# A change to a kernel

A Trainium2 kernel in raw Bass. Each change is traced through the code before it is run; then its result is given, and at the end why.

## The inputs

From the reference program:

~~~python
kernel_name = 'mk_adaln_ffn_d1_seqx_r2_c5e9a0'
~~~

The reference program's inputs, by name, type and shape:

~~~text
x: float32 [8, 512, 2048]
itok_B_6_15: int32 [8]
L0_cond_base_weight: float32 [2048, 2048]
L0_cond_base_bias: float32 [2048]
L0_cond_lora_A_w: float32 [32, 16, 2048]
L0_cond_lora_B_w: float32 [32, 2048, 16]
L0_ffn_Wq: float32 [64, 2048]
L0_ffn_Wr: float32 [48, 64]
L0_ffn_aux_keys: float32 [512, 64]
L0_ffn_aux_values: float32 [512, 2048]
L0_ffn_Wvd: float32 [128, 2048]
L0_ffn_Wvu: float32 [2048, 128]
L0_ffn_Wu1: float32 [512, 2048]
L0_ffn_bu1: float32 [512]
L0_ffn_Wu2: float32 [1, 512]
L0_ffn_bu2: float32 [1]
L0_ffn_gate_w1: float32 []
L0_ffn_gate_bias: float32 []
L0_ffn_log_rel: float32 [512]
~~~

## The kernel

This version passes the check below. Parts that the changes do not touch are left out, as marked.

~~~python
import concourse.bass as bass
from concourse import mybir
from contextlib import ExitStack
P = 128
D = 2048
KT = D // P
NB = 8
S = 512
TT = S // P
RANK = 16
KL = 6 * RANK
BOT = 64
RDIM = 48
SLOTS = 512
VB = 128
FU = D // 4
FT = FU // P
NTOK = NB * S
HT = KT // 2
WT = HT * P
NPAIR = NB // 2
NPROD = 7
PAIR = NPROD * HT
TILES = NPAIR * PAIR
NX = 12
NXR = 8
NW = 3
NWR = 3
NST = 3
NBANK = 4
SENTINEL = -3.0e38
MASKED = -1.0e30
M1, M2, M6, M7, M4, M5, M3 = range(NPROD)
H_PRODUCTS = (M2, M4, M5, M3)
# ... lines 35 to 54 left out
):
    f32 = mybir.dt.float32
    f32r = mybir.dt.float32r
    ALU = mybir.AluOpType
    ACT = mybir.ActivationFunctionType
    AX = mybir.AxisListType
    ADD, SUB, MULT = ALU.add, ALU.subtract, ALU.mult
    h_dram = nc.dram_tensor("h_dram", (NB, KT, P, S), f32, kind="Internal").ap()
    s2_dram = nc.dram_tensor("s2_dram", (HT, P, S), f32, kind="Internal").ap()
    t_dram = nc.dram_tensor("t_dram", (4, HT, P, WT), f32, kind="Internal").ap()
    T1, T2, T3, T4 = range(4)
    ctx = ExitStack()
    with ctx:
        def sem(name):
            return ctx.enter_context(nc.semaphore(name))
        def wait(eng, semaphore, value):
            if value > 0:
                eng.wait_ge(semaphore, value)
        place = [(nc.sbuf_base + 63) // 64 * 64]
        def at(offset, name, shape, dt=f32):
            return nc.alloc_sbuf_tensor_at(name, shape, dt, offset=offset, align_bytes=64)
        def size(shape):
            n = 4
            for d in shape[1:]:
                n *= d
            return (n + 63) // 64 * 64
        def sb(name, shape, dt=f32):
            here = place[0]
            place[0] += size(shape)
            return at(here, name, shape, dt)
        def region(n):
            here = place[0]
            place[0] += n
            return here
        K = 1024
# ... lines 90 to 129 left out
        v_t = at(at_v, "v_t", [P, HT, S])
# ... lines 131 to 173 left out
        bank = [ctx.enter_context(nc.psum_tensor(f"bank{i}", [P, 512], f32)) for i in range(8)]
# ... lines 175 to 181 left out
        consts = sem("consts")
# ... lines 183 to 192 left out
        s1_ready = sem("s1_ready")
        s2_ready = sem("s2_ready")
        s3_ready = sem("s3_ready")
        s4_ready = sem("s4_ready")
# ... lines 197 to 208 left out
        h_ready = sem("h_ready")
# ... lines 210 to 273 left out
        TOPK_STEPS = 5
        GATE_STEPS = 8
        def tile_of(g):
            return g // PAIR, g // HT % NPROD, g % HT
        def h_index(p, q, o):
            return (p * 4 + H_PRODUCTS.index(q)) * HT + o
        def h_place(p, q, o):
            return {M2: (2 * p, o), M4: (2 * p + 1, o), M5: (2 * p + 1, HT + o), M3: (2 * p, HT + o)}[q]
        def x_index(p, q, k):
            return (p * NPROD + q) * HT + k
        def x_hi(i):
            return xop[:, i % NX, 0, :]
        def x_lo(i):
            return xop[:, i % NX, 1, :]
        PREP_AT = {1: (0,), 2: (1,), 3: (2,), 5: (3,), 7: (4, 5, 6, 7)}
# ... lines 289 to 306 left out
        W_PLACE = {(kind, g): n for n, (_, _, kind, g) in enumerate(entries)}
        def w_raw(kind, g):
            return wraw[:, W_PLACE[kind, g] % NWR, :]
        def wait_w(eng, kind, g):
            n = W_PLACE[kind, g]
            eng.wait_ge(w_in[n % NWR], 16 * (n // NWR + 1))
        def is_stored(n):
            kind, g = entries[n][2:4]
            return kind == "t4" or kind == "tile" and g < PAIR and tile_of(g)[1] in (M7, M5)
        def wait_stored(eng, kind, g):
            n = W_PLACE[kind, g]
            eng.wait_ge(t_out[n % NWR], 16 * sum(is_stored(i) for i in range(n % NWR, n + 1, NWR)))
        def wait_all_stored(eng):
            for place in range(NWR):
                eng.wait_ge(t_out[place], 16 * sum(is_stored(i) for i in range(place, len(entries), NWR)))
        def t_count(what, o):
            base = {"t1": 0, "t2": HT}
            if what in base:
                return base[what] + o + 1
            order = [("t4", i, T4_AT + i) for i in range(HT)] + [("t3", i, T3_AT + i) for i in range(HT)] \
                + [("t1b", i, T1B_AT + i) for i in range(HT)]
            order.sort(key=lambda e: (e[2], e[0] != "t3"))
            return 2 * HT + [e[0:2] for e in order].index((what, o)) + 1
# ... lines 330 to 345 left out
        X_PLACE = {e: n for n, e in enumerate(x_entries)}
        OPERAND = {"x11": M1, "x12": M2, "x22s": M6, "x22": M4, "x22b": M5, "x12s": M3}
        SOURCE = {M1: "x11", M2: "x12", M6: "x22s", M4: "x22", M5: "x22b", M3: "x12s"}
        def x_raw(name, p, k):
            return xraw[:, X_PLACE[name, p, k] % NXR, :]
        def wait_x(eng, name, p, k):
            n = X_PLACE[name, p, k]
            eng.wait_ge(xr_in[n % NXR], 16 * (n // NXR + 1))
        def wait_x_used(eng, i):
            n, k = i // HT, i % HT
            if k == HT - 1:
                eng.wait_ge(main_done, (n + 1) * HT)
            else:
                eng.wait_ge(x_used, n * (HT - 1) + k + 1)
        def prepared(p, q):
            return (p, q + 1) if q < M3 else (p + 1, M1)
        B_SPLIT = {(M1, 5): 0, (M2, 2): 1, (M7, 6): 2, (M4, 2): 3, (M4, 6): 4, (M5, 2): 5, (M5, 6): 6, (M3, 2): 7}
        def b_place(p, j):
            return ((2 * p, 0), (2 * p, 1), (2 * p + 1, 0), (2 * p + 1, 1),
                    (2 * p + 1, 2), (2 * p + 1, 3), (2 * p, 2), (2 * p, 3))[j]
        def b_chunk(p, q, o):
            return 8 * p + 2 * H_PRODUCTS.index(q) + o // 4
        SEGMENT = {M2: 0, M4: 1, M5: 1, M3: 2}
        STATS_AT = {(M6, 1): 0, (M3, 2): 1, (M1, 2): 2}
        VALUES_AT = {PAIR + M6 * HT + i: i for i in range(KT)}
        ROWS = NB + 2
        STEPS = NB * KT
        SCORE_AT = {1: 0, 4: 1, 7: 2, 10: 3}
        TURN_AT = {3: 0, 6: 1, 9: 2, 12: 3}
        Z_AT = {7: 0, 13: 1}
        AUX_LAG = 2 * KT - 1
        NAUX = NB * KT
        def aux_bank_of(a):
            return aux_bank if a < (NB - 1) * KT + 1 else bank[a % 4]
        def aux_of(step):
            a = step - AUX_LAG
            return a if 0 <= a < NAUX else None
        block = ctx.enter_context(nc.Block())
        @block.sync
        def _(sp):
            def adapter(b):
                return sp.value_load(ids_sb[0:1, bass.ds(b, 1)], min_val=0, max_val=lora_a.shape[0] - 1)
            def load_w(n):
                when, _, kind, g = entries[n]
                if n >= NWR:
                    _, _, old, og = entries[n - NWR]
                    if old == "tile":
# ... lines 393 to 396 left out
                        if p == 0 and q in (M7, M5):
                            wait_stored(sp, "tile", og)
                    elif old == "t2":
                        sp.wait_ge(t_ready, t_count("t2", og % HT))
# ... lines 401 to 435 left out
            def load_x(n):
                name, p, k = x_entries[n]
                if n >= NXR:
# ... lines 439 to 441 left out
                    if old in ("a11", "a21") or (old == "x11" and op > 0):
                        sp.wait_ge(s3_ready, HT * op + ok + 1)
                    if old == "x22s":
                        sp.wait_ge(s2_out[ok], 16 * (op + 1))
                    if old == "b21":
                        sp.wait_ge(s1_ready, HT * op + ok + 1)
                    if old == "s2":
                        sp.wait_ge(s4_ready, HT * op + ok + 1)
                into, done = xraw[:, n % NXR, :], xr_in[n % NXR]
                if name == "s2":
# ... lines 452 to 457 left out
            def load_a(p):
                wait(sp, al_ready, p)
                for i in range(2):
                    sp.dma_start(a_raw[:, i, :, :], lora_a[adapter(2 * p + i)]).then_inc(a_in, 16)
            def load_b(p, j):
                b, c = b_place(p, j)
                wait(sp, bl_ready, 8 * p + j)
                which = adapter(b)
                for r in range(6):
                    sp.dma_start(b_raw[r * RANK:(r + 1) * RANK, :], lora_b[which, c]).then_inc(b_in, 16)
            def load_t(o):
                sp.dma_start(t_res[:, o, :], w[HT + o, :, 0:WT]).then_inc(tb_in[o], 16)
# ... lines 470 to 543 left out
            def load_h(m):
                c, k = m // KT, m % KT
                if m < 4:
                    sp.wait_ge(v_ready, HT * NPAIR)
                    sp.wait_ge(h_ready, h_index(NPAIR - 1, M5, HT - 1) + 1)
                wait(sp, hl_ready, m - 3)
                if k == 0 and c % 2 == 0:
                    done = 4 * HT * (c // 2 + 1)
                    for i in range(NST):
                        sp.wait_ge(h_out[i], 16 * ((done - i + NST - 1) // NST))
                sp.dma_start(hraw[:, m % 4, :], h_dram[c, k]).then_inc(hr_in[m % 4], 16)
            def load_r(a):
                b, o = a // KT, a % KT
                if a == 0:
                    sp.wait_ge(main_done, TILES)
                    sp.wait_ge(wl_ready, TILES)
                wait(sp, r_ready, a - 3)
                sp.dma_start(r_x[:, a % 4, :], x[b, o]).then_inc(rx_in[a % 4], 16)
                wait(sp, out_ready, a - 3)
                sp.dma_start(r_h[:, a % 4, :], h_dram[b, o]).then_inc(rh_in[a % 4], 16)
# ... lines 564 to 574 left out
        def _(pool):
            filled = ((ones[:], 1.0), (ident[:], 0.0), (a_sp[:].bitcast(f32), 0.0))
            for i, (tile, value) in enumerate(filled):
                wait(pool, consts, i)
                pool.memset(tile, value).then_inc(consts, 1)
            pool.wait_ge(consts, 3)
            pool.affine_select(out=ident[:], in_=ident[:], compare_op=ALU.not_equal, fill=1.0, base=0,
                               pattern=[[-1, P]], channel_multiplier=1).then_inc(consts, 1)
            def make_t1(o):
                wait_w(pool, "tile", o)
                pool.wait_ge(tb_in[o], 16)
                pool.tensor_tensor(t_res[:, o, :], t_res[:, o, :], w_raw("tile", o), SUB).then_inc(t_ready, 1)
            def make_t2(o):
                g = M2 * HT + o
                wait_w(pool, "t2", g)
                pool.wait_ge(t_ready, t_count("t1", o))
                pool.tensor_tensor(t_res[:, o, :], w_raw("t2", g), t_res[:, o, :], SUB).then_inc(t_ready, 1)
            def make_t4(o):
                g = M6 * HT + o
                wait_w(pool, "t4", g)
                pool.wait_ge(t_ready, t_count("t2", o))
                pool.tensor_tensor(w_raw("t4", g), w_raw("t4", g), t_res[:, o, :], SUB).then_inc(t_ready, 1)
            def make_t3(o):
                g = M7 * HT + o
                wait_w(pool, "tile", g)
                pool.wait_ge(t_ready, t_count("t2", o))
                pool.tensor_tensor(w_raw("tile", g), w_raw("tile", g), t_res[:, o, :], SUB).then_inc(t_ready, 1)
            def make_t1_again(o):
                g = M5 * HT + o
                wait_w(pool, "tile", g)
                pool.wait_ge(t_ready, t_count("t2", o))
                pool.tensor_tensor(w_raw("tile", g), w_raw("tile", g), t_res[:, o, :], SUB).then_inc(t_ready, 1)
            def make_s3(p, k):
                first = "a11" if p == 0 else "x11"
                wait_x(pool, first, p, k)
                wait_x(pool, "a21", p, k)
                if p > 0:
                    pool.wait_ge(h_ready, h_index(p - 1, M5, k) + 1)
                pool.tensor_tensor(v_t[:, k, :], x_raw("a21", p, k), x_raw(first, p, k), SUB).then_inc(s3_ready, 1)
            def make_s2(p, k):
                wait_x(pool, "x22s", p, k)
                pool.wait_ge(s3_ready, HT * p + k + 1)
                tile = x_raw("x22s", p, k)
                pool.tensor_tensor(tile, tile, v_t[:, k, :], ADD).then_inc(s2_ready, 1)
            def make_s1(p, k):
                wait_x(pool, "b21", p, k)
                wait_x(pool, "x22b", p, k)
                tile = x_raw("x22b", p, k)
                pool.tensor_tensor(tile, tile, x_raw("b21", p, k), ADD).then_inc(s1_ready, 1)
            def make_s4(p, k):
                wait_x(pool, "x12s", p, k)
                wait_x(pool, "s2", p, k)
                tile = x_raw("x12s", p, k)
                pool.tensor_tensor(tile, tile, x_raw("s2", p, k), SUB).then_inc(s4_ready, 1)
            for g in range(TILES):
                p, q, o = tile_of(g)
                if p == 0 and q == M1:
                    if o == 0:
                        make_t1(0)
                    if o < HT - 1:
                        make_t1(o + 1)
                    make_s3(0, o)
                if p == 0 and q == M2:
                    make_t2(o)
                if p == 0 and 0 <= g - T3_AT < HT:
                    make_t3(g - T3_AT)
                if p == 0 and q == M6:
                    make_t4(o)
                if p == 0 and 0 <= g - T1B_AT < HT:
                    make_t1_again(g - T1B_AT)
                if q == M2:
                    make_s2(p, o)
                if q == M4:
                    make_s1(p, o)
                if q == M5:
                    make_s4(p, o)
                if q == M3 and p < NPAIR - 1:
                    make_s3(p + 1, o)
                if g == PAIR + M2 * HT:
                    pool.wait_ge(t_ready, t_count("t1b", HT - 1))
                    pool.wait_ge(t2_out, 16 * HT)
                    pool.wait_ge(s2_ready, HT + 1)
                    pool.memset(g_b[BOT:P, :].bitcast(f32), 0.0).then_inc(consts, 1)
                    pool.wait_ge(consts, 5)
                    pool.memset(k_b[BOT:P, :].bitcast(f32), 0.0).then_inc(consts, 1)
                    pool.wait_ge(consts, 6)
            wait_x_used(pool, x_index(NPAIR - 1, M3, HT - 1))
            pool.wait_ge(s4_ready, HT * NPAIR)
            pool.memset(qb[BOT:P, :].bitcast(f32), 1.0).then_inc(qb_ready, 1)
            pool.wait_ge(qb_ready, 1)
            for a in range(NAUX):
                pool.wait_ge(rx_in[a % 4], 16 * (a // 4 + 1))
                pool.wait_ge(rh_in[a % 4], 16 * (a // 4 + 1))
                pool.tensor_tensor(r_h[:, a % 4, :], r_h[:, a % 4, :], r_x[:, a % 4, :], ADD).then_inc(r_ready, 1)
        @block.scalar
        def _(act):
            def to_hi(dst, src):
                return act.activation(dst, src, ACT.Copy)
            def keep_m1(g):
                p, q, o = tile_of(g)
                act.wait_ge(main_done, g + 1)
                if p > 0:
                    act.wait_ge(h_ready, h_index(p - 1, M3, o) + 1)
                act.activation(u_t[:, o, :], main_ps[g % NBANK][:], ACT.Copy).then_inc(m1_kept, 1)
            def split_w_hi(g):
                p, q, o = tile_of(g)
                wait(act, main_done, g - NW + 1)
                if p == 0 and q == M6:
                    act.wait_ge(t_ready, t_count("t2", o))
                    src = t_res[:, o, :]
                else:
                    wait_w(act, "tile", g)
                    if p == 0 and q == M7:
                        act.wait_ge(t_ready, t_count("t3", o))
                    if p == 0 and q == M5:
                        act.wait_ge(t_ready, t_count("t1b", o))
                    src = w_raw("tile", g)
                to_hi(wsp[:, g % NW, 0, :], src).then_inc(wh_ready, 1)
                if p == 0 and q == M6:
                    act.dma_start(t_dram[T2, o], src).then_inc(t2_out, 16)
                if p == 0 and q == M7:
                    act.dma_start(t_dram[T3, o], src).then_inc(t_out[W_PLACE["tile", g] % NWR], 16)
                if p == 0 and q == M5:
                    act.dma_start(t_dram[T1, o], src).then_inc(t_out[W_PLACE["tile", g] % NWR], 16)
            def store_t4(o):
                act.wait_ge(t_ready, t_count("t4", o))
                act.dma_start(t_dram[T4, o], w_raw("t4", M6 * HT + o))\
                    .then_inc(t_out[W_PLACE["t4", M6 * HT + o] % NWR], 16)
            def split_a_hi(p):
                act.wait_ge(a_in, 32 * (p + 1))
                wait(act, lora2_done, p)
                to_hi(a_sp[:, :, 0, 0:RANK], a_raw[:, 0, :, :])
                to_hi(a_sp[:, 0:HT, 1, 0:RANK], a_raw[:, 1, 0:HT, :])
                to_hi(a_sp[:, :, 3, 0:RANK], a_raw[:, 1, :, :]).then_inc(ah_ready, 1)
            def split_b_hi(p, j):
                act.wait_ge(b_in, 6 * 16 * (8 * p + j + 1))
                wait(act, lb_done, (8 * p + j - 1) * 4)
                to_hi(b_sp[:, j % 2, :], b_raw[:]).then_inc(bh_ready, 1)
            def split_x_hi(p, q, k):
# ... lines 714 to 716 left out
                if q == M7:
                    act.wait_ge(s3_ready, HT * p + k + 1)
                    src = v_t[:, k, :]
                else:
                    wait_x(act, SOURCE[q], p, k)
                    if q == M6:
                        act.wait_ge(s2_ready, HT * p + k + 1)
                    if q == M5:
                        act.wait_ge(s1_ready, HT * p + k + 1)
                    if q == M3:
                        act.wait_ge(s4_ready, HT * p + k + 1)
                    src = x_raw(SOURCE[q], p, k)
                to_hi(x_hi(i), src).then_inc(xh_ready, 1)
                if q == M6:
                    if p > 0:
                        act.wait_ge(s4_ready, HT * (p - 1) + k + 1)
                    act.dma_start(s2_dram[k], src).then_inc(s2_out[k], 16)
            def ax1_hi(p):
                act.wait_ge(lora1_done, p + 1)
                wait(act, lb_done, 4 * HT * p)
                act.activation(ax1[0:32, :], lora_ps[0:32, :], ACT.Copy)
                act.activation(ax1[64:96, :], lora_ps[0:32, :], ACT.Copy).then_inc(ax1h_ready, 1)
            def ax2_hi(p):
                act.wait_ge(lora2_done, p + 1)
                act.activation(ax2[32:64, :], lora_ps[32:64, :], ACT.Copy)
                act.activation(ax2[64:96, :], lora_ps[32:64, :], ACT.Copy).then_inc(ax2h_ready, 1)
            def square_and_store(g):
                p, q, o = tile_of(g)
                n = h_index(p, q, o)
                b, of = h_place(p, q, o)
                act.wait_ge(h_ready, n + 1)
                act.dma_start(h_dram[b, of], stage[:, n % NST, 0, :]).then_inc(h_out[n % NST], 16)
                act.activation(stage[:, n % NST, 1, :], stage[:, n % NST, 0, :], ACT.Square).then_inc(sq_ready, 1)
            def values_copy():
                act.wait_ge(vslice_used, KT)
                act.activation(vw_sb[:], set_a[:], ACT.Copy).then_inc(setup_act, 1)
            def values_hi():
                act.wait_ge(setup_pe, 1)
                to_hi(v_sp[:, 0, :, :], set_b[:].rearrange("p (s v) -> p s v", s=TT)).then_inc(setup_act, 1)
            def router_keys_copy():
                act.wait_ge(setup_pe, 2)
                act.activation(rk_sb[:], set_a[0:RDIM, :], ACT.Copy).then_inc(setup_act, 1)
            def router_factor_copy():
                act.wait_ge(setup_pe, 3)
                act.activation(fac[0:BOT, :], set_b[0:BOT, :], ACT.Copy, scale=float(RDIM) ** -0.5)\
                    .then_inc(setup_act, 1)
                act.wait_ge(setup_act, 4)
                to_hi(g_a[0:BOT, :], fac[0:BOT, :])
                to_hi(g_a[BOT:P, :], fac[0:BOT, :])
                to_hi(g_b[BOT:BOT + 1, :], fac[BOT:BOT + 1, :])
                to_hi(g_b[96:97, :], fac[96:97, :]).then_inc(setup_act, 1)
            def keys_hi():
                act.wait_ge(setup_dve, 2)
                act.activation(fac[0:BOT, :], keys_sb[:], ACT.Copy, scale=float(BOT) ** -0.5).then_inc(setup_act, 1)
                act.wait_ge(setup_act, 6)
                to_hi(k_a[0:BOT, :], fac[0:BOT, :])
                to_hi(k_a[BOT:P, :], fac[0:BOT, :])
                to_hi(k_b[BOT:BOT + 1, :], fac[BOT:BOT + 1, :])
                to_hi(k_b[96:97, :], fac[96:97, :]).then_inc(setup_act, 1)
                act.wait_ge(small_in, 96)
                act.activation(gb_half[:], gb_sb[:], ACT.Copy, scale=0.5)
                act.activation(gw_half[:], gw_sb[:], ACT.Copy, scale=0.5)
                act.activation(bu2_half[:], bu2_sb[:], ACT.Copy, scale=0.5)
            def split_wu_hi(j):
                wait_w(act, "wu", j)
                raw = w_raw("wu", j).rearrange("p (k f) -> p k f", k=2)
                for i in range(2):
                    k = 2 * j + i
                    if k == 0:
                        act.wait_ge(setup_dve, 3)
                    if k == 5:
                        wait_x_used(act, x_index(NPAIR - 1, M3, 0) - 1)
                    if k == 9:
                        act.wait_ge(xl_ready, NPROD * HT * NPAIR)
                    if k >= 13:
                        wait_x_used(act, x_index(NPAIR - 1, M3, 0) + k - 13)
                    to_hi(wu[k][:, 0, :], raw[:, i, :]).then_inc(wuh_ready, 1)
            def split_wq_hi():
                wait_w(act, "wq", 0)
                act.wait_ge(lora2_done, NPAIR)
                to_hi(wq_sp[:, :, 0:BOT], w_raw("wq", 0).rearrange("p (k f) -> p k f", k=KT)).then_inc(wqh_ready, 1)
            def split_wvu_hi(j):
                wait_w(act, "wvu", j)
                act.wait_ge(h_ready, 4 * HT * NPAIR)
                to_hi(wvu_sp[:, 0, j * WT:(j + 1) * WT], w_raw("wvu", j)).then_inc(vuh_ready, 1)
            act.wait_ge(consts, 1)
            act.activation(nmax[:], ones[:, 0:1], ACT.Copy)
            split_x_hi(0, M1, 0)
            split_w_hi(0)
            split_x_hi(0, M1, 1)
            split_x_hi(0, M1, 2)
            act.wait_ge(consts, 3)
            split_a_hi(0)
            for k in range(3, HT):
                split_x_hi(0, M1, k)
            split_w_hi(1)
            for g in range(TILES):
                p, q, o = tile_of(g)
                if (q, o) == (M2, 1):
                    ax1_hi(p)
                if (q, o) == (M4, 1):
                    ax2_hi(p)
                if g > 0 and tile_of(g - 1)[1] == M1:
# ... lines 820 to 824 left out
                if (q, o) in B_SPLIT:
                    split_b_hi(p, B_SPLIT[q, o])
                if q == M3 and o == 4 and p < NPAIR - 1:
                    split_a_hi(p + 1)
                pp, pq = prepared(p, q)
                if pp < NPAIR:
                    for k in PREP_AT.get(o, ()):
                        split_x_hi(pp, pq, k)
# ... lines 833 to 853 left out
            def h_hi(m):
                act.wait_ge(hr_in[m % 4], 16 * (m // 4 + 1))
                wait(act, h_used, m - 1)
                if m < 2:
                    act.wait_ge(h_ready, h_index(NPAIR - 1, M5, HT - 1) + 1)
                to_hi(h_sp[:, m % 2, 0, :], hraw[:, m % 4, :]).then_inc(hh_ready, 1)
            def gelus(c):
                wait(act, acc_step, c * FT)
                if c == 0:
                    act.wait_ge(sum_ready, 4 * HT * NPAIR)
                    for i in range(NST):
                        act.wait_ge(h_out[i], 16 * ((4 * HT * NPAIR - i + NST - 1) // NST))
                for m in range(FT):
                    act.wait_ge(u_done, FT * c + m + 1)
                    act.activation(gact[:, m, :], u_ps[m][:], ACT.Gelu_apprx_tanh,
                                   bias=bu1_sb[:, m:m + 1]).then_inc(gelu_ready, 1)
            def query_copy(b):
                act.wait_ge(h_used, (b + 1) * KT)
                wait(act, wgt_ready, b * TT)
                wait(act, wt_done, b * TT)
                if b == 0:
                    wait_x_used(act, x_index(NPAIR - 1, M3, HT - 1))
                act.activation(att[0:BOT, :], q_ps[BOT:P, :], ACT.Copy).then_inc(qt_ready, 1)
            def query_hi(b):
                act.wait_ge(qf_ready, b + 1)
                wait(act, at_done, b * TT)
                act.activation(qa[0:BOT, :], rep[0:BOT, :], ACT.Copy).then_inc(qh_ready, 1)
                act.activation(qb[0:BOT, :], rep[0:BOT, :], ACT.Copy).then_inc(qh_ready, 1)
            def exp_tile(i):
                act.wait_ge(topk, TOPK_STEPS * (i + 1))
                act.activation(att[:], att[:], ACT.Exp, bias=nmax[:], accum_out=esum[:]).then_inc(exp_ready, 1)
            def wt_hi(i):
                b, t = i // TT, i % TT
                act.wait_ge(wt_done, i + 1)
                if t % 2 == 0:
                    wait(act, z_done, b * (TT // 2) + t // 2)
                to_hi(wt_sp[:, 0, :, t % 2, :], wz_ps[:].rearrange("p (s t) -> p s t", s=TT)).then_inc(wth_ready, 1)
            def z_hi(b, half):
                act.wait_ge(z_done, b * (TT // 2) + half + 1)
                wait(act, aux_done, (b - 1) * KT)
                to_hi(z_sp[:, b % 2, 0, half * 2 * P:(half + 1) * 2 * P], wz_ps[:, 0:2 * P]).then_inc(zh_ready, 1)
            def store_out(a):
                act.wait_ge(out_ready, a + 1)
                act.dma_start(out[a // KT, a % KT], o_st[:, a % 4, :]).then_inc(out_in[a % 4], 16)
# ... lines 898 to 930 left out
        def _(dve):
            def lo(dst, src, hi):
                return dve.tensor_tensor(dst, src, hi.bitcast(f32), SUB)
            def split_w_lo(g):
                p, q, o = tile_of(g)
                dve.wait_ge(wh_ready, g + 1)
                src = t_res[:, o, :] if p == 0 and q == M6 else w_raw("tile", g)
                lo(wsp[:, g % NW, 1, :], src, wsp[:, g % NW, 0, :]).then_inc(wl_ready, 1)
            def split_a_lo(p):
                dve.wait_ge(ah_ready, p + 1)
                lo(a_sp[:, :, 0, RANK:], a_raw[:, 0, :, :], a_sp[:, :, 0, 0:RANK])
                lo(a_sp[:, 0:HT, 1, RANK:], a_raw[:, 1, 0:HT, :], a_sp[:, 0:HT, 1, 0:RANK])
                lo(a_sp[:, :, 3, RANK:], a_raw[:, 1, :, :], a_sp[:, :, 3, 0:RANK]).then_inc(al_ready, 1)
            def split_b_lo(p, j):
                dve.wait_ge(bh_ready, 8 * p + j + 1)
                lo(b_sp[64:KL, j % 2, :], b_raw[64:KL, :], b_sp[64:KL, j % 2, :]).then_inc(bl_ready, 1)
            def split_x_lo(p, q, k):
                i = x_index(p, q, k)
                dve.wait_ge(xh_ready, i + 1)
                src = v_t[:, k, :] if q == M7 else x_raw(SOURCE[q], p, k)
                lo(x_lo(i), src, x_hi(i)).then_inc(xl_ready, 1)
            def ax1_lo(p):
                dve.wait_ge(ax1h_ready, p + 1)
                lo(ax1[32:64, :], lora_ps[0:32, :], ax1[0:32, :]).then_inc(ax1_ready, 1)
            def ax2_lo(p):
                dve.wait_ge(ax2h_ready, p + 1)
                lo(ax2[0:32, :], lora_ps[32:64, :], ax2[32:64, :]).then_inc(ax2_ready, 1)
            def combine(g):
                p, q, o = tile_of(g)
                ps = main_ps[g % NBANK][:]
                if q == M6:
                    dve.wait_ge(main_done, g + 1)
                    dve.wait_ge(h_ready, h_index(p, M2, o) + 1)
                    dve.tensor_tensor(u_t[:, o, :], ps, u_t[:, o, :], ADD).then_inc(u_ready, 1)
                if q == M7:
                    dve.wait_ge(main_done, g + 1)
                    dve.wait_ge(u_ready, HT * p + o + 1)
                    dve.wait_ge(xl_ready, x_index(p, M7, o) + 1)
                    dve.wait_ge(s2_ready, HT * p + o + 1)
                    dve.tensor_tensor(v_t[:, o, :], ps, u_t[:, o, :], ADD).then_inc(v_ready, 1)
                if q == M5:
                    dve.wait_ge(main_done, g + 1)
                    dve.wait_ge(u_ready, HT * p + o + 1)
                    dve.tensor_tensor(u_t[:, o, :], ps, u_t[:, o, :], ADD).then_inc(u4_ready, 1)
            def finish(g):
                p, q, o = tile_of(g)
                n = h_index(p, q, o)
                b, of = h_place(p, q, o)
                dve.wait_ge(lb_done, n + 1)
                if q == M2:
                    dve.wait_ge(m1_kept, HT * p + o + 1)
                    rest = u_t[:, o, :]
                elif q == M3:
                    dve.wait_ge(u4_ready, HT * p + o + 1)
                    rest = u_t[:, o, :]
                else:
                    dve.wait_ge(v_ready, HT * p + o + 1)
                    rest = v_t[:, o, :]
                wait(dve, h_out[n % NST], 16 * (n // NST))
                wait(dve, sum_ready, n - NST + 1)
                if n == 0:
                    dve.wait_ge(small_in, 96)
                dve.scalar_tensor_tensor(stage[:, n % NST, 0, :], main_ps[g % NBANK][:], bias_sb[:, of:of + 1], rest,
                                         ADD, ADD).then_inc(h_ready, 1)
            def add_sums(g):
                p, q, o = tile_of(g)
                n = h_index(p, q, o)
                seg = 3 * p + SEGMENT[q]
                into = sums[:, seg % 2, :, :]
                dve.wait_ge(sq_ready, n + 1)
                if o == 0 and q != M5:
                    wait(dve, stats_done, seg - 1)
                    dve.tensor_copy(into, stage[:, n % NST, :, :]).then_inc(sum_ready, 1)
                else:
                    dve.wait_ge(sum_ready, n)
                    dve.tensor_tensor(into, into, stage[:, n % NST, :, :], ADD).then_inc(sum_ready, 1)
            def copy_stats(seg):
                p, s = seg // 3, seg % 3
                dve.wait_ge(stats_done, seg + 1)
                dst = stats[:, 2 * p + (s == 1), :, :]
                src = stat_ps.rearrange("p (a t) -> p a t", a=2)
                if s < 2:
                    dve.tensor_copy(dst, src).then_inc(stats_ready, 1)
                else:
                    dve.wait_ge(stats_ready, seg - 1)
                    dve.tensor_tensor(dst, src, dst, ADD).then_inc(stats_ready, 1)
            def values_lo():
                dve.wait_ge(setup_act, 2)
                lo(v_sp[:, 1, :, :], set_b[:].rearrange("p (s v) -> p s v", s=TT), v_sp[:, 0, :, :])\
                    .then_inc(setup_dve, 1)
            def factors_lo():
                dve.wait_ge(setup_act, 5)
                dve.wait_ge(consts, 6)
                lo(g_b[0:BOT, :], fac[0:BOT, :], g_a[0:BOT, :])
                lo(g_b[96:97, :], fac[96:97, :], g_b[96:97, :]).then_inc(setup_dve, 1)
            def keys_lo():
                dve.wait_ge(setup_act, 7)
                lo(k_b[0:BOT, :], fac[0:BOT, :], k_a[0:BOT, :])
                lo(k_b[96:97, :], fac[96:97, :], k_b[96:97, :]).then_inc(setup_dve, 1)
            def split_wu_lo(j):
                raw = w_raw("wu", j).rearrange("p (k f) -> p k f", k=2)
                for i in range(2):
                    k = 2 * j + i
                    dve.wait_ge(wuh_ready, k + 1)
                    lo(wu[k][:, 1, :], raw[:, i, :], wu[k][:, 0, :]).then_inc(wul_ready, 1)
            def split_wq_lo():
                dve.wait_ge(wqh_ready, 1)
                lo(wq_sp[:, :, BOT:], w_raw("wq", 0).rearrange("p (k f) -> p k f", k=KT), wq_sp[:, :, 0:BOT])\
                    .then_inc(wql_ready, 1)
            def split_wvu_lo(j):
                dve.wait_ge(vuh_ready, j + 1)
                f = slice(j * WT, (j + 1) * WT)
                lo(wvu_sp[:, 1, f], w_raw("wvu", j), wvu_sp[:, 0, f]).then_inc(vul_ready, 1)
            split_x_lo(0, M1, 0)
            split_w_lo(0)
            split_x_lo(0, M1, 1)
            split_x_lo(0, M1, 2)
            split_a_lo(0)
            for k in range(3, HT):
                split_x_lo(0, M1, k)
            split_w_lo(1)
            for g in range(TILES):
                p, q, o = tile_of(g)
                if (q, o) == (M2, 1):
                    ax1_lo(p)
                if (q, o) == (M4, 1):
                    ax2_lo(p)
                if g > 0:
                    combine(g - 1)
                if g > 1 and tile_of(g - 2)[1] in H_PRODUCTS:
                    add_sums(g - 2)
                if g + 2 < TILES:
                    split_w_lo(g + 2)
                if (q, o) in B_SPLIT:
                    split_b_lo(p, B_SPLIT[q, o])
                if q == M3 and o == 4 and p < NPAIR - 1:
                    split_a_lo(p + 1)
                pp, pq = prepared(p, q)
                if pp < NPAIR:
                    for k in PREP_AT.get(o, ()):
                        split_x_lo(pp, pq, k)
                if (q, o - 1) in STATS_AT:
                    seg = 3 * p + STATS_AT[q, o - 1] - (3 if q == M1 else 0)
                    if seg >= 0:
                        copy_stats(seg)
                if g == PAIR + M4 * HT + 1:
                    values_lo()
                if g == PAIR + M4 * HT + 7:
                    factors_lo()
                if g == PAIR + M5 * HT + 1:
                    keys_lo()
                if p == NPAIR - 1 and q == M3:
                    if o < 6:
                        split_wu_lo(o)
                    elif o == 6:
                        split_wq_lo()
                    else:
                        split_wu_lo(6)
                if g > 0 and tile_of(g - 1)[1] in H_PRODUCTS:
                    finish(g - 1)
            add_sums(TILES - 2)
            finish(TILES - 1)
            split_wu_lo(7)
            def carry():
                dve.memset(carrier[:], 0.0)
            def h_lo(m):
                dve.wait_ge(hh_ready, m + 1)
                lo(h_sp[:, m % 2, 1, :], hraw[:, m % 4, :], h_sp[:, m % 2, 0, :]).then_inc(hl_ready, 1)
            def query_sum(b):
                dve.wait_ge(qt_ready, b + 1)
                dve.tensor_tensor(rep[0:BOT, :], q_ps[0:BOT, :], att[0:BOT, :], ADD).then_inc(qf_ready, 1)
                dve.wait_ge(qh_ready, 2 * b + 1)
                dve.wait_ge(qf_ready, b + 1)
                wait(dve, at_done, b * TT)
                lo(qa[BOT:P, :], rep[0:BOT, :], qa[0:BOT, :]).then_inc(qab_ready, 1)
            def selected(i):
                dve.wait_ge(sc_done, i + 1)
                dve.wait_ge(qab_ready, i // TT + 1)
                dve.wait_ge(qh_ready, 2 * (i // TT) + 2)
                carry()
                dve.max(top8[:], s_ps[:]).then_inc(topk, 1)
                dve.wait_ge(topk, TOPK_STEPS * i + 1)
                carry()
                dve.match_replace(rep[:], top8[:], s_ps[:], SENTINEL).then_inc(topk, 1)
                dve.wait_ge(topk, TOPK_STEPS * i + 2)
                dve.tensor_scalar(rep[:], rep[:], SENTINEL, MASKED, ALU.not_equal, MULT).then_inc(topk, 1)
            def masked(i):
                dve.wait_ge(topk, TOPK_STEPS * i + 3)
                dve.wait_ge(at_done, i + 1)
                wait(dve, wt_done, i)
                dve.tensor_tensor(att[:], s_ps[:], rep[:], ADD).then_inc(topk, 1)
                dve.wait_ge(topk, TOPK_STEPS * i + 4)
                dve.tensor_reduce(nmax[:], att[:], AX.X, ALU.max, negate=True).then_inc(topk, 1)
            def normalise(i):
                b, t = i // TT, i % TT
                dve.wait_ge(exp_ready, i + 1)
                dve.reciprocal(rsum[:], esum[:]).then_inc(rsum_ready, 1)
                dve.wait_ge(rsum_ready, i + 1)
                dve.wait_ge(gate_step, GATE_STEPS * (b + 1))
                dve.tensor_scalar(att[:], att[:], rsum[:], gt[:, b % 2, t:t + 1], MULT, MULT).then_inc(wgt_ready, 1)
            def wt_lo(i):
                t = i % TT
                dve.wait_ge(wth_ready, i + 1)
                lo(wt_sp[:, 1, :, t % 2, :], wz_ps[:].rearrange("p (s t) -> p s t", s=TT), wt_sp[:, 0, :, t % 2, :])\
                    .then_inc(wtl_ready, 1)
            def z_lo(b, half):
                f = slice(half * 2 * P, (half + 1) * 2 * P)
                dve.wait_ge(zh_ready, b * (TT // 2) + half + 1)
                lo(z_sp[:, b % 2, 1, f], wz_ps[:, 0:2 * P], z_sp[:, b % 2, 0, f]).then_inc(zl_ready, 1)
            def variances():
                dve.wait_ge(stats_ready, 3 * NPAIR)
                dve.tensor_scalar(mean_t[:], stats[:, :, 0, :], 1.0 / D, None, MULT).then_inc(mstep, 1)
                dve.wait_ge(mstep, 1)
                dve.tensor_tensor(mean_t[:], mean_t[:], mean_t[:], MULT).then_inc(mstep, 1)
                dve.wait_ge(mstep, 2)
                dve.scalar_tensor_tensor(var_t[:], stats[:, :, 1, :], 1.0 / D, mean_t[:], MULT, SUB).then_inc(mstep, 1)
                dve.wait_ge(mstep, 3)
                dve.tensor_scalar(var_t[:], var_t[:], 0.0, None, ALU.max).then_inc(mstep, 1)
            def sum_of_logs():
                dve.wait_ge(ln_ready, 1)
                dve.tensor_reduce(rowsum[:], norm_t[:].rearrange("p b t -> p (b t)"), AX.X, ADD).then_inc(mstep, 1)
            def mean_of_logs():
                dve.wait_ge(mean_done, 1)
                dve.tensor_scalar(inv_t[:], mean_ps, 1.0 / NTOK, 1e-6, MULT, ADD).then_inc(mstep, 1)
                dve.wait_ge(mstep, 6)
                dve.reciprocal(inv_t[:], inv_t[:]).then_inc(mstep, 1)
                dve.wait_ge(mstep, 7)
                dve.tensor_scalar(norm_t[:], norm_t[:], inv_t[:], 0.5, MULT, MULT).then_inc(mstep, 1)
            def gelu_sum(c):
                wait(dve, learned_done, c)
                for m in range(FT):
                    dve.wait_ge(gelu_ready, c * FT + m + 1)
                    if m == 0:
                        dve.tensor_scalar(acc[:], gact[:, 0, :], wu2_sb[:, 0:1], None, MULT).then_inc(acc_step, 1)
                    else:
                        dve.wait_ge(acc_step, c * FT + m)
                        dve.scalar_tensor_tensor(acc[:], gact[:, m, :], wu2_sb[:, m:m + 1], acc[:], MULT, ADD)\
                            .then_inc(acc_step, 1)
            def gate(c):
                step = GATE_STEPS * c
                g = gt[:, c % 2, :]
                dve.wait_ge(tanh_ready, 2 * c + 1)
                dve.tensor_scalar(un[:], sg[:], 1.25, 1.25, MULT, ADD).then_inc(gate_step, 1)
                dve.wait_ge(gate_step, step + 1)
                dve.wait_ge(mstep, 8)
                dve.tensor_tensor(un[:], un[:], norm_t[:, c, :], ADD).then_inc(gate_step, 1)
                dve.wait_ge(gate_step, step + 2)
                dve.tensor_scalar(un[:], un[:], 0.0, 5.0, ALU.max, ALU.min).then_inc(gate_step, 1)
                dve.wait_ge(gate_step, step + 3)
                dve.tensor_scalar(un[:], un[:], 0.5, 1.0 / 1.5, SUB, MULT).then_inc(gate_step, 1)
                dve.wait_ge(gate_step, step + 4)
                dve.tensor_scalar(un[:], un[:], 0.0, 1.0, ALU.max, ALU.min).then_inc(gate_step, 1)
                dve.wait_ge(tanh_ready, 2 * c + 2)
                dve.tensor_scalar(g, g, 0.5, 0.5, MULT, ADD).then_inc(gate_step, 1)
                dve.wait_ge(gate_step, step + 6)
                dve.tensor_scalar(keep[:], g, 0.05, None, ALU.is_ge).then_inc(gate_step, 1)
                dve.wait_ge(gate_step, step + 7)
                dve.tensor_tensor(g, g, keep[:], MULT).then_inc(gate_step, 1)
            def add_out(a):
                dve.wait_ge(aux_done, a + 1)
                dve.wait_ge(r_ready, a + 1)
                wait(dve, out_in[a % 4], 16 * (a // 4))
                dve.tensor_tensor(o_st[:, a % 4, :], aux_bank_of(a)[:], r_h[:, a % 4, :], ADD).then_inc(out_ready, 1)
            for step in range(ROWS * KT):
                c, k = step // KT, step % KT
# ... lines 1196 to 1230 left out
        def _(pe):
# ... lines 1232 to 1260 left out
            def stats_pass(seg):
                p, s = seg // 3, seg % 3
                pe.wait_ge(sum_ready, 4 * HT * p + (HT, 3 * HT, 4 * HT)[s])
                wait(pe, stats_ready, seg)
                for i in range(2):
                    for t in range(TT):
                        last = pe.matmul(stat_ps[:, i * TT + t:i * TT + t + 1], sums[:, seg % 2, i, t * P:(t + 1) * P],
                                         ones[:, 0:1], start=True, stop=True)
                last.then_inc(stats_done, 1)
            def values_pass(i):
                if i == 0:
                    pe.wait_ge(wvd_in, 16)
                pe.wait_ge(values_ready[i % 2], 16 * (i // 2 + 1))
                pe.matmul(set_a[:], wvd_sb[:, i, :], values_in[:, i % 2, :], start=(i == 0), stop=(i == KT - 1))\
                    .then_inc(vslice_used, 1)
            def values_turned():
                pe.wait_ge(setup_act, 1)
                for s in range(TT):
                    last = pe.transpose(set_b[:, s * P:(s + 1) * P], vw_sb[:, s * P:(s + 1) * P], ident[:])
                last.then_inc(setup_pe, 1)
            def router_keys():
                pe.wait_ge(keys_in, 80)
                pe.matmul(set_a[0:RDIM, :], wrt_sb[:], keys_sb[:], start=True, stop=True).then_inc(setup_pe, 1)
            def router_factor():
                pe.wait_ge(setup_act, 3)
                pe.wait_ge(setup_dve, 1)
                pe.matmul(set_b[0:BOT, :], wr_sb[:], rk_sb[:], start=True, stop=True).then_inc(setup_pe, 1)
            for g in range(TILES):
# ... lines 1289 to 1291 left out
                if g >= NBANK:
# ... lines 1293 to 1299 left out
                    else:
                        pe.wait_ge(h_ready, h_index(ep, eq, eo) + 1)
                for k in range(HT):
                    i = x_index(p, q, k)
# ... lines 1304 to 1333 left out
            def u_pass(step):
# ... lines 1335 to 1338 left out
                for m in range(FT):
                    if k == 0:
                        if c == 0:
                            pe.wait_ge(h_ready, h_index(*tile_of(TILES - NBANK + m)) + 1)
                        else:
                            pe.wait_ge(gelu_ready, (c - 1) * FT + m + 1)
# ... lines 1345 to 1351 left out
            def query_pass(step):
                c, k = step // KT, step % KT
                if k == 0:
                    if c == 0:
                        pe.wait_ge(wql_ready, 1)
                        pe.wait_ge(setup_dve, 3)
                    else:
                        pe.wait_ge(qf_ready, c)
                pe.matmul(q_ps[:], wq_sp[:, k, :], h_sp[:, step % 2, 0, :], start=(k == 0), stop=False)
                pe.matmul(q_ps[:], wq_sp[:, k, :], h_sp[:, step % 2, 1, :], start=False, stop=(k == KT - 1))\
                    .then_inc(h_used, 1)
            def learned_pass(c):
                pe.wait_ge(acc_step, (c + 1) * FT)
                wait(pe, zl_ready, c * (TT // 2))
                for t in range(TT):
                    last = pe.matmul(learned_ps[:, t:t + 1], acc[:, t * P:(t + 1) * P], ones[:, 0:1],
                                     start=True, stop=True)
                last.then_inc(learned_done, 1)
            def score_pass(i):
                t = i % TT
                pe.wait_ge(qab_ready, i // TT + 1)
                pe.wait_ge(qh_ready, 2 * (i // TT) + 2)
                if i == 0:
                    pe.wait_ge(qb_ready, 1)
                wait(pe, topk, TOPK_STEPS * i)
                tok = slice(t * P, (t + 1) * P)
                pe.matmul(s_ps[:], qa[:, tok], g_a[:], start=True, stop=False)
                pe.matmul(s_ps[:], qb[:, tok], g_b[:], start=False, stop=True).then_inc(sc_done, 1)
            def attention_pass(i):
                t = i % TT
                pe.wait_ge(topk, TOPK_STEPS * i + 2)
                tok = slice(t * P, (t + 1) * P)
                pe.matmul(s_ps[:], qa[:, tok], k_a[:], start=True, stop=False)
                pe.matmul(s_ps[:], qb[:, tok], k_b[:], start=False, stop=True).then_inc(at_done, 1)
            def turn_pass(i):
                b = i // TT
                pe.wait_ge(wgt_ready, i + 1)
                wait(pe, wtl_ready, i)
                wait(pe, zl_ready, i // 2)
                pe.wait_ge(tanh_ready, 2 * b + 1)
                for s in range(TT):
                    last = pe.transpose(wz_ps[:, s * P:(s + 1) * P], att[:, s * P:(s + 1) * P], ident[:])
                last.then_inc(wt_done, 1)
            def z_pass(b, half):
                pe.wait_ge(wtl_ready, b * TT + 2 * half + 2)
                parts = [(0, 0), (0, 1), (1, 0)]
                for s in range(TT):
                    for j, (v, m) in enumerate(parts):
                        last = pe.matmul(wz_ps[:, 0:2 * P], v_sp[:, v, s, :], wt_sp[:, m, s, :, :],
                                         start=(s == 0 and j == 0), stop=(s == TT - 1 and j == 2))
                last.then_inc(z_done, 1)
            def aux_pass(a):
                b, o = a // KT, a % KT
                pe.wait_ge(zl_ready, (b + 1) * (TT // 2))
                if a == 0:
                    pe.wait_ge(vul_ready, 2)
                wait(pe, out_ready, a if a <= (NB - 1) * KT else max((NB - 1) * KT + 1, a - 3))
                ps = aux_bank_of(a)[:]
                f = slice(o * P, (o + 1) * P)
                pe.matmul(ps, wvu_sp[:, 0, f], z_sp[:, b % 2, 0, :], start=True, stop=False)
                pe.matmul(ps, wvu_sp[:, 0, f], z_sp[:, b % 2, 1, :], start=False, stop=False)
                pe.matmul(ps, wvu_sp[:, 1, f], z_sp[:, b % 2, 0, :], start=False, stop=True).then_inc(aux_done, 1)
# ... lines 1414 to 1438 left out
def kernel(**inputs):
# ... lines 1440 to 1442 left out
    def arr(name):
        return np.asarray(inputs[name])
# ... lines 1445 to 1475 left out
    for name, a in given.items():
        a = np.ascontiguousarray(a)
        arrays[f"in_{name}"] = a
        args.append(nc.dram_tensor(f"in_{name}", a.shape, mybir.dt.from_np(a.dtype), kind="ExternalInput").ap())
    out_t = nc.dram_tensor("out_0", (NB, KT, P, S), mybir.dt.float32, kind="ExternalOutput").ap()
# ... lines 1481 to 1485 left out
~~~

## The check

Each version is built for the chip and then run in the instruction-level simulator with its race detector on. The run must end, and the outputs must be finite and agree with the reference within bounds. A version can fail by a data race, a semaphore race, a deadlock, NaN or inf, wrong values, a read of memory that it has not written, or a refusal by the build. The simulator fills memory that was never written with NaN and refuses most reads of bytes that still belong to an earlier tile.

## Change 1, to the kernel above

~~~diff
--- before.py
+++ after.py
@@ -642,24 +642,22 @@
                     make_t4(o)
                 if p == 0 and 0 <= g - T1B_AT < HT:
                     make_t1_again(g - T1B_AT)
-                if q == M2:
-                    make_s2(p, o)
-                if q == M4:
-                    make_s1(p, o)
-                if q == M5:
-                    make_s4(p, o)
-                if q == M3 and p < NPAIR - 1:
-                    make_s3(p + 1, o)
+                if p == 0 and q == M2:
+                    make_s2(0, o)
+                if p == 0 and q == M4:
+                    make_s1(0, o)
+                if p == 0 and q == M5:
+                    make_s4(0, o)
                 if g == PAIR + M2 * HT:
                     pool.wait_ge(t_ready, t_count("t1b", HT - 1))
                     pool.wait_ge(t2_out, 16 * HT)
-                    pool.wait_ge(s2_ready, HT + 1)
+                    pool.wait_ge(s4_ready, HT)
                     pool.memset(g_b[BOT:P, :].bitcast(f32), 0.0).then_inc(consts, 1)
                     pool.wait_ge(consts, 5)
                     pool.memset(k_b[BOT:P, :].bitcast(f32), 0.0).then_inc(consts, 1)
                     pool.wait_ge(consts, 6)
             wait_x_used(pool, x_index(NPAIR - 1, M3, HT - 1))
-            pool.wait_ge(s4_ready, HT * NPAIR)
+            pool.wait_ge(consts, 6)
             pool.memset(qb[BOT:P, :].bitcast(f32), 1.0).then_inc(qb_ready, 1)
             pool.wait_ge(qb_ready, 1)
             for a in range(NAUX):
@@ -1041,6 +1039,28 @@
                 dve.wait_ge(vuh_ready, j + 1)
                 f = slice(j * WT, (j + 1) * WT)
                 lo(wvu_sp[:, 1, f], w_raw("wvu", j), wvu_sp[:, 0, f]).then_inc(vul_ready, 1)
+            def make_s3(p, k):
+                first = "a11" if p == 0 else "x11"
+                wait_x(dve, first, p, k)
+                wait_x(dve, "a21", p, k)
+                if p > 0:
+                    dve.wait_ge(h_ready, h_index(p - 1, M5, k) + 1)
+                dve.tensor_tensor(v_t[:, k, :], x_raw("a21", p, k), x_raw(first, p, k), SUB).then_inc(s3_ready, 1)
+            def make_s2(p, k):
+                wait_x(dve, "x22s", p, k)
+                dve.wait_ge(s3_ready, HT * p + k + 1)
+                tile = x_raw("x22s", p, k)
+                dve.tensor_tensor(tile, tile, v_t[:, k, :], ADD).then_inc(s2_ready, 1)
+            def make_s1(p, k):
+                wait_x(dve, "b21", p, k)
+                wait_x(dve, "x22b", p, k)
+                tile = x_raw("x22b", p, k)
+                dve.tensor_tensor(tile, tile, x_raw("b21", p, k), ADD).then_inc(s1_ready, 1)
+            def make_s4(p, k):
+                wait_x(dve, "x12s", p, k)
+                wait_x(dve, "s2", p, k)
+                tile = x_raw("x12s", p, k)
+                dve.tensor_tensor(tile, tile, x_raw("s2", p, k), SUB).then_inc(s4_ready, 1)
             split_x_lo(0, M1, 0)
             split_w_lo(0)
             split_x_lo(0, M1, 1)
@@ -1061,6 +1081,14 @@
                     add_sums(g - 2)
                 if g + 2 < TILES:
                     split_w_lo(g + 2)
+                if p > 0 and q == M2:
+                    make_s2(p, o)
+                if p > 0 and q == M4:
+                    make_s1(p, o)
+                if p > 0 and q == M5:
+                    make_s4(p, o)
+                if q == M3 and p < NPAIR - 1:
+                    make_s3(p + 1, o)
                 if (q, o) in B_SPLIT:
                     split_b_lo(p, B_SPLIT[q, o])
                 if q == M3 and o == 4 and p < NPAIR - 1:
~~~

### Trace

1. The diff, hunk by hunk.
- Pool loop: `make_s2`, `make_s1`, `make_s4` now run only for p == 0, and `make_s3(p + 1, o)` leaves Pool. This touches `xraw` slots, `v_t`, and `s1_ready` to `s4_ready`.
- Pool memset gate at g == PAIR + M2*HT: `s2_ready, HT + 1` becomes `s4_ready, HT`. This touches `g_b`, `k_b` and `consts`.
- Pool tail: `s4_ready, HT * NPAIR` becomes `consts, 6` ahead of the `qb` memset.
- Vector: four new helpers with the same bodies.
- Vector loop: after `split_w_lo(g + 2)` and before the splits, s2, s1 and s4 are made for p > 0, and s3 for p + 1 in M3.

2. Totals. Pool's `make_s3(0, o)` in M1 gives `s3_ready` 8. Vector adds 8 in each M3 of p = 0, 1, 2, which gives 32. For s2, s1 and s4, Pool gives 8 and Vector gives 8 for each of p = 1, 2, 3, which is 32 each. Every target of the form `HT * p + k + 1` keeps its meaning if Vector's first increment comes after Pool's eighth.

3. Is that handover ordered?
- s2 and s3: in p = 0, Vector's combine of M7 tile 7 executes `dve.wait_ge(s2_ready, HT * p + o + 1)`, which is 8. Pool's `make_s2(0, 7)` waited for `s3_ready` 8. Both counts are therefore full before Vector's M3 loop, where its first s3 increment occurs.
- s1: `split_x_lo(0, M5, 7)` waits for `xh_ready`, and Scalar raised that after `act.wait_ge(s1_ready, 8)`. Vector's first s1 increment comes in p = 1.
- s4: `split_x_lo(0, M3, 7)` follows Scalar's wait for `s4_ready` 8 in the same way.
No wait can be met by a mixture of the two engines' increments.

4. Data read by the new Vector instructions. The Trainium skill's VectorE page says that DRAIN does not make a same-engine read after write safe, so each such pair needs a semaphore.
- `make_s2(1, 0)` reads `v_t[:, 0]`, written by `make_s3(1, 0)`. It waits for `s3_ready` 9.
- `split_x_lo(1, M6, 0)` reads the slot that `make_s2` changed in place. Its `xh_ready` wait follows Scalar's `s2_ready` 9 wait.
- The x22b and x12s slots are covered by `s1_ready` and `s4_ready` through Scalar in the same way.
- `split_x_lo(1, M7, k)` reads `v_t` after `xh_ready`, and Scalar waited for `s3_ready`.
The DMA data has `wait_x` in each helper, at 16 per use of a slot.

5. Overwriting `v_t`. `make_s3(1, k)` overwrites a row last read by `finish` of M5 tile k. The wait is `h_index(0, M5, k) + 1`. For k = 7 that finish runs at the end of iteration (M3, 0), long before `make_s3(1, 7)` at (M3, 7). For k = 0 it ran at (M5, 1). Pool's read in `make_s2(0, k)` was covered by `s2_ready` in combine of M7. Scalar's M7 read was covered by `xh_ready` in the low split. In later pairs, combine of M7 waits for `xl_ready` of its row and `s2_ready`, both now reached by earlier Vector instructions: `make_s2(p, 7)` is at (M2, 7), before any M7 combine.

6. Can Vector wait on its own later work through h_ready or s3_ready? `make_s3(p + 1, o)` needs an earlier finish, as shown in step 5. `make_s2(p, o)` needs s3 made during the previous pair's M3. M3 covers o = 0 to 7, so all eight exist. At (M2, 7) the order is `make_s2(p, 7)`, then `split_x_lo` for k = 4 to 7. Had the makes followed the splits, `split_x_lo(p, M6, 7)` would wait through Scalar on its own successor; they precede them.

7. Can Vector wait on an `xraw` slot that only its own later split frees? There are eight slots. In M2, just before the split at o = 7, x22s rows 4, 5, 6 and 7 are unsplit, so four slots are held. In M4, if loads go in pairs, b21 and x22b of rows 4 to 7 fill exactly eight slots. The load of x22b row 7 would then replace x22b row 3, which is split at o = 5. Row 6 replaces row 2, split at o = 3; row 5 replaces row 1, split at o = 2; row 4 replaces row 0, split at o = 1. Each is freed before its new use at o = 7, 6, 5, 4. M5 (s2 with x12s) and M3 (a21 with x11) have the same arithmetic. `s1_ready` and `s4_ready` free the partner slots even earlier. Capacity suffices under that order.

8. The SP issue order matters as well. Vector now needs row 4 at o = 4 rather than at o = 7. A load queued behind a weight load could close a cycle. At iteration g Vector has already done `split_w_lo(g + 2)`, so with NWR = 3 the tile load for g + 5 can go; only an x load queued behind the load for g + 6 would block. The SP schedule, the entry order and part of `load_x` are left out, so this cannot be settled. No printed line shows a cycle.

9. Does the Pool memset gate lose an ordering? Pool formerly passed `make_s3(1, k)` waits on `h_ready`, which put it behind Vector's M5 finishes of pair 0. Now it can arrive earlier. The printed waits, t1b finished and `t2_out` 128, suggest that `g_b` and `k_b` overlay `t_res`; the layout is left out. Readers of `t_res` are Pool's makes (`t_ready`), Scalar's store (`t2_out`), and the M6 splits of tiles 16 to 23, `split_w_hi` on Scalar and, behind its `wh_ready`, `split_w_lo` on Vector. For that last pair, `make_t1_again(7)` waits for the raw tile of g = 47. Its slot must have been released by tiles near 44, whose low splits follow tile 23 on Vector. The release wait is in a partly omitted function. Reusing a slot without it would already overwrite live weights, so the M6 readers are behind Pool.

10. The new `s4_ready, HT` wait covers Pool's own last sums of pair 0, and `consts` still goes 4, 5, 6. In the tail, `wait_x_used` for i = 223 needs `main_done` 224. TensorE can reach that only after the last operand splits, hence after `make_s4(3, 7)`. Dropping `s4_ready` 32 therefore loses no order for `qb`, and `consts` 6 covers Pool's memsets.

11. Operand legality. All new operands are fp32 SBUF tiles over 128 partitions starting at partition 0, so both inputs share a start quadrant. The in-place output has the same pattern as its input. No allocation grows. SUB and ADD keep operand order, so the values match.

12. Weighing. The handover of semaphores, the `v_t` reuse and the in-place sums close on printed lines. The remaining risk is a hang if SP issues an x load behind something Vector releases later. The riskiest new access is the Vector write of `v_t` in `make_s3(p + 1, k)`, closed by `dve.wait_ge(h_ready, h_index(p - 1, M5, k) + 1)`. The forecast is a pass.

Verdict before the run: it passes the check (chance of passing: 76 in 100).

### Result

The version failed with a data race.

~~~text
RaceCondition: Single-core race (core 0)
WRITE(g_b_93) without proper synchronization with prior op WRITE(g_b_93) which is Pool instruction #82, but this WRITE is only synchronized with Pool instructions through #81.
Prior Instruction I-3432 :  PL Memset wait:S[s4_ready]>=8 out=[dt.float32@g_b_93_set+32768:[[512, 64], [1, 512]]] mode=Const constant=0  update:S[consts]++1
Current Instruction I-4788 : ACT Activation out=[dt.float32r@g_b_93_set+32768:[[512, 1], [1, 512]]] in=[dt.float32@fac_101_set+32768:[[512, 1], [1, 512]], 0, 1, 0] func=ActivationFunctionType.Copy 
~~~

## Trying a fix

Both writes hit `g_b` from partition 64. The prior one is Pool's memset #82, with its wait `s4_ready` 8 and its increment of `consts`; the current one is Scalar's `to_hi(g_b[BOT:BOT + 1, :], ...)` in `router_factor_copy`. Scalar waits there only for `setup_pe` 3 and `setup_act` 4. TensorE raises that `setup_pe` behind `setup_dve` 1, from `values_lo`, which waits only for `setup_act` 2. None leads to `consts`. Before the change Pool issued `make_s2(1, 1)` and later sums after both memsets, so Scalar's `s2_ready` and `s1_ready` waits for pair 1 carried the order. The guards `p == 0` moved those increments to Vector. A repair must order Scalar behind the memsets: `consts` 6 says so directly. `keys_hi` already has it, through `setup_dve` 2, since `factors_lo` waits for `consts` 6.

~~~diff
--- before.py
+++ after.py
@@ -757,4 +757,5 @@
             def router_factor_copy():
                 act.wait_ge(setup_pe, 3)
+                act.wait_ge(consts, 6)
                 act.activation(fac[0:BOT, :], set_b[0:BOT, :], ACT.Copy, scale=float(RDIM) ** -0.5)\
                     .then_inc(setup_act, 1)
~~~

`consts` reaches 6 only when the `k_b` memset has finished, and that memset waits for 5, raised by the `g_b` memset. Scalar's writes to both tiles then follow Pool's. No later increment of `consts` is printed. Pool's gate needs only pair 0 sums, `t_ready` and `t2_out`, so no cycle with Scalar appears. The risk left is another order once carried by Pool's sums, perhaps in left-out loads that reuse early memory. Chance of passing: 82 in 100.

The patched version passed the check.

The run confirms that the wait on `consts` 6 removes the reported race and that no other fault shows; the patched version was not run on a chip. It cures the fault and keeps every moved sum. It is slightly wider than the `g_b` writes need: `consts` 5 certifies the `g_b` memset, and the wait also holds back the scaled copy into `fac` and the writes of `g_a`. No printed line needs a second mend.

## Why change 1 failed

The deciding rule comes from the Trainium skill's architecture page: engines run independently and order between them comes only through semaphores. What protected these lines before was `make_s2(1, 1)`, which Pool ran behind `pool.wait_ge(consts, 6)` and which raised `s2_ready` to 10. Scalar waited for 10 in `split_x_hi(1, M6, 1)`, during M2 of pair 1. The call of `router_factor_copy` is in left-out lines, but its wait for `setup_pe` 3 puts its writes later than that: TensorE raises the third count behind `setup_dve` 1, which Vector raises in `values_lo` in M4 of pair 1, after `split_x_lo(1, M6, 1)` has waited for Scalar's high split. A late memset would zero the written rows, so a chip is exposed too, though the memset would likely finish early; not run.

The trace in hindsight. Step 9 failed, and step 10, whose statements are true, stopped short of the same gap. Step 9 asked "Does the Pool memset gate lose an ordering?" and tested only which accesses precede the memset. It never listed who uses `g_b` afterwards. Its closing words, "the M6 readers are behind Pool", also turn the order round: what its argument needs is that those reads come before Pool's memset. Step 10 closed with "`consts` 6 covers Pool's memsets", which holds for Pool's own tail, not for Scalar.

It was assumed that moving the makes affected only the data they touch. Comparing `factors_lo`, which has `dve.wait_ge(consts, 6)`, with `router_factor_copy`, which had no such wait before its `g_b` writes, would have exposed the gap.

Step 3 checked the meaning of the counts correctly, but not what a Pool increment had also certified. Step 12 therefore named the wrong riskiest place. The possible hang of step 8 did not appear: the patched version keeps the same moved makes and ended in the simulator.

To carry over. When instructions that raise a semaphore move to another engine, list what the old engine did before each increment, and find for every later user of that memory a wait that still covers it. Check the consumers of a memset as well as the accesses before it.
